# A change to a kernel

A Trainium2 kernel in Tile for eight cores. Each change is traced through the code before it is run; then its result is given, and at the end why.

## The inputs

From the reference program:

~~~python
kernel_name = 'mk_early_fusion_d1_tok_img512_r4_6033d2'
~~~

The reference program's inputs, by name, type and shape, before any split over the cores:

~~~text
x: bfloat16 [64, 3, 224, 224]
txt: bfloat16 [64, 128, 128]
L0_tok_W: bfloat16 [128, 2352]
L0_tok_b: bfloat16 [128]
L0_tok_class_token: bfloat16 [1, 128]
L0_tok_pos_embed: bfloat16 [65, 128]
L0_attn_W_qkv: bfloat16 [128, 256]
L0_attn_gn_qkv_scale: bfloat16 [256]
L0_attn_gn_qkv_bias: bfloat16 [256]
L0_attn_rel_emb: bfloat16 [32, 511]
L0_attn_gn_out_scale: bfloat16 [128]
L0_attn_gn_out_bias: bfloat16 [128]
L0_ffn_Wg: bfloat16 [128, 8]
L0_ffn_W1: bfloat16 [8, 128, 512]
L0_ffn_b1: bfloat16 [8, 512]
L0_ffn_W2: bfloat16 [8, 512, 128]
L0_ffn_b2: bfloat16 [8, 128]
~~~

## The kernel

This version passes the check below. Lines that stand in the diff are not repeated here, as marked.

~~~python
import numpy as np
import ml_dtypes
from concourse import mybir, bass
AF = mybir.ActivationFunctionType
ALU = mybir.AluOpType
AX = mybir.AxisListType
F32 = mybir.dt.float32
I32 = mybir.dt.int32
BF = mybir.dt.bfloat16
L = 193
NT = 25
LI = 200
TK = 97
def input_shard_spec():
    A = ("core_a", "core_b", "hbm")
    return {"x": (A, None, None, None), "txt": (A, None, None)}
def _consts():
    p = np.arange(128)[:, None]
    n = np.arange(128)[None, :]
    ident = (p == n).astype(np.float32)
# ... lines 21 to 31 stand in the diff
    cb = np.concatenate([ident, cmat, onesm, maskq, maskz, fold.reshape(128, 256), msub], axis=1)
    g8 = (p // 8 == n // 8) / 8.0
    g4 = (p // 4 == n // 4) / 4.0
    h = (n % 64) // 8
    d = n % 8
    selq = (p == h * 16 + 8 + d).astype(np.float32)
# ... lines 38 to 44 stand in the diff
    out = outs[0]
    V, S, G, T = nc.vector, nc.scalar, nc.gpsimd, nc.tensor
    cb_np, cf_np = _consts()
    cb_d = nc.inline_tensor(cb_np, name="cbf16")
    hot_np = np.zeros((8, 8, 128), np.float32)
    hot_np[np.arange(8), np.arange(8), 0] = 1.0
    hot_d = nc.inline_tensor(hot_np.astype(ml_dtypes.bfloat16), name="hotrow")
    cf_d = nc.inline_tensor(cf_np, name="cf32")
    with tc.sbuf_pool(name="cst", bufs=1) as cst, \
         tc.sbuf_pool(name="wk", bufs=1) as wk, \
         tc.tile_pool(name="dr", bufs=1, space=bass.MemoryType.DRAM) as dr, \
         tc.psum_pool(name="pa", bufs=3) as pa, \
         tc.psum_pool(name="ph", bufs=2) as ph, \
         tc.psum_pool(name="po", bufs=1) as po:
        def atile(shape, dt=F32):
            return pa.tile(shape, dt, name="a", tag="a")
        def htile(shape, dt=F32):
            return ph.tile(shape, dt, name="h", tag="h")
        su = wk
        t0_cm = tc.sbuf_pool(name="t0", bufs=1)
        t0 = t0_cm.__enter__()
        Wn = t0.tile([128, 2352], BF, name="Wn")
# ... lines 67 to 81 stand in the diff
        hot = t0.tile([8, 8, 128], BF, name="hot")
# ... lines 83 to 97 stand in the diff
        G.dma_start(out=pr[0:1, :], in_=ins["L0_tok_class_token"][:, :])
        G.dma_start(out=pr[1:2, :], in_=ins["L0_tok_b"][:].unsqueeze(0))
        for r, nm in ((2, "L0_attn_gn_qkv_scale"), (4, "L0_attn_gn_qkv_bias")):
            v = ins[nm][:].rearrange("(o h t) -> o h t", o=1, h=8)
            dst = pr[r:r + 1, :].rearrange("o (h t) -> o h t", h=8)
            G.dma_start(out=dst[:, :, 0:8], in_=v[:, :, 8:16])
            G.dma_start(out=dst[:, :, 8:16], in_=v[:, :, 0:8])
            G.dma_start(out=pr[r + 1:r + 2, :].rearrange("o (h t) -> o h t", h=8), in_=v[:, :, 16:32])
        G.dma_start(out=pr[6:7, :], in_=ins["L0_attn_gn_out_scale"][:].unsqueeze(0))
        G.dma_start(out=pr[7:8, :], in_=ins["L0_attn_gn_out_bias"][:].unsqueeze(0))
        G.dma_start(out=pr[8:16, :], in_=ins["L0_ffn_b2"][:, :])
# ... lines 109 to 122 stand in the diff
        onesm = cb[:, o:o + 128]; o += 128
        maskq = cb[:, o:o + 16]; o += 16
        maskz = cb[:, o:o + 32]; o += 32
# ... lines 126 to 133 stand in the diff
        G.memset(onec[:], 1.0)
        S.preload_act_table_set("natural_log_exp_and_others")
        eps5 = cst.tile([128, 1], F32, name="eps5")
# ... lines 137 to 154 stand in the diff
        wV = cst.tile([128, 8, 16], BF, name="wV")
        wQ = cst.tile([128, 8, 8], BF, name="wQ")
        wK = cst.tile([128, 8, 8], BF, name="wK")
        G.tensor_copy(wA[:, :, 0:8], wn[:, :, 8:16])
        G.tensor_copy(wA[:, :, 8:16], wn[:, :, 0:8])
        G.tensor_copy(wV[:], wn[:, :, 16:32])
        G.tensor_copy(wQ[:], wn[:, :, 0:8])
        G.tensor_copy(wK[:], wn[:, :, 8:16])
        scr = [dr.tile([2, 128, L], BF, name=f"scr{p}") for p in range(4)]
        PT = cst.tile([128, 16], F32, name="PT")
        posT = cst.tile([128, 65], F32, name="posT")
        ps = atile([128, 1024], BF)
        T.transpose(ps[:, 0:16], pr[:], ident[0:16, 0:16])
        T.transpose(ps[:, 16:81], pos[:], ident[0:65, 0:65])
        V.tensor_copy(PT[:], ps[:, 0:16])
        V.tensor_copy(posT[:], ps[:, 16:81])
        gos, gob = PT[:, 6:7], PT[:, 7:8]
        b2c = cst.tile([128, 1], F32, name="b2c")
        V.tensor_reduce(out=b2c[:], in_=PT[:, 8:16], axis=AX.X, op=ALU.add)
        V.tensor_scalar(out=b2c[:], in0=b2c[:], scalar1=2.0, scalar2=None, op0=ALU.mult)
        WT = su.tile([84, 28, 128], BF, name="WT")
        Wv = Wn[:].rearrange("h (q j) -> h q j", j=28)
        for k in range(2):
            wp = htile([128, 2, 1024], BF)
            for j in range(14):
                T.transpose(wp[0:84, j // 7, 128 * (j % 7):128 * (j % 7) + 128], Wv[:, :, 14 * k + j], ident)
            for q in range(2):
                eng = V.tensor_copy if q == 0 else S.copy
                eng(WT[:, 14 * k + 7 * q:14 * k + 7 * q + 7, :],
# ... lines 184 to 191 stand in the diff
            S.copy(h[:, :, 65:L], tp[:, 0:256].rearrange("p (b t) -> p b t", b=2))
            pt = atile([128, 2, 64])
            xv = xt[p % 2][:].rearrange("q b y (w j) -> q (b y) w j", j=28)
            for j in range(28):
                T.matmul(pt[:].rearrange("h b (y w) -> h (b y) w", w=8), lhsT=WT[:, j, :], rhs=xv[:, :, :, j],
                         start=(j == 0), stop=(j == 27))
            V.scalar_tensor_tensor(out=h[:, :, 1:65], in0=pt[:], scalar=PT[:, 1:2],
                                   in1=posT[:, 1:65].unsqueeze(1).to_broadcast([128, 2, 64]),
                                   op0=ALU.add, op1=ALU.mult)
            V.tensor_tensor(out=h[:, :, 0:1], in0=PT[:, 0:1].unsqueeze(1).to_broadcast([128, 2, 1]),
                            in1=posT[:, 0:1].unsqueeze(1).to_broadcast([128, 2, 1]), op=ALU.mult)
            yield
            hc = atile([128, 2, L])
            T.matmul(hc[:], lhsT=cmat, rhs=h[:, :, 0:L], start=True, stop=True)
            sq = su.tile([128, 2, L], BF, name="sq", tag="sq", bufs=1)
            S.activation(sq[:], hc[:], AF.Square)
            va = atile([128, 2, L])
            T.matmul(va[:], lhsT=onesm, rhs=sq[:], start=True, stop=True)
# ... lines 210 to 222 stand in the diff
                T.matmul(qk[64 * b:64 * b + 64, 1], lhsT=wK[:].rearrange("c h e -> c (h e)"), rhs=xl[:, b, ::-1], start=True, stop=True)
            st = wk.tile([128, 4, 6], F32, name="st", tag="st", bufs=2)
            mv = wk.tile([128, 4, 3], F32, name="mv", tag="mv", bufs=2)
            for k in range(4):
                V.bn_stats(out=st[:, k], in_=av[:, k // 2, L * (k % 2):L * (k % 2) + L])
            for k in range(4):
                V.bn_aggr(out=mv[:, k, 0:2], in_=st[:, k])
            V.tensor_tensor(out=mv[:, :, 2], in0=mv[:, :, 0], in1=mv[:, :, 0], op=ALU.mult)
            gp = atile([128, 64])
            T.matmul(gp[:, 0:12], lhsT=g8, rhs=mv[:].rearrange("p a b -> p (a b)"), start=True, stop=True)
            gs = wk.tile([128, 4, 3], F32, name="gs", tag="gs", bufs=2)
            V.tensor_copy(gs[:].rearrange("p a b -> p (a b)"), gp[:, 0:12])
            vg = wk.tile([128, 4], F32, name="vg", tag="vg", bufs=2)
            m2 = wk.tile([128, 4], F32, name="m2", tag="m2", bufs=2)
            V.tensor_tensor(out=m2[:], in0=gs[:, :, 0], in1=gs[:, :, 0], op=ALU.mult)
            V.tensor_tensor(out=vg[:], in0=gs[:, :, 1], in1=gs[:, :, 2], op=ALU.add)
            V.scalar_tensor_tensor(out=vg[:], in0=vg[:], scalar=1e-4, in1=m2[:], op0=ALU.add, op1=ALU.subtract)
            rsqrt(vg[:], 128, 4)
            ac = wk.tile([128, 4, 2], F32, name="ac", tag="ac", bufs=2)
            V.tensor_tensor(out=ac[:, :, 0].rearrange("p (k b) -> p k b", k=2), in0=vg[:].rearrange("p (k b) -> p k b", k=2),
                            in1=PT[:, 2:4].unsqueeze(2).to_broadcast([128, 2, 2]), op=ALU.mult)
            V.tensor_tensor(out=m2[:], in0=gs[:, :, 0], in1=ac[:, :, 0], op=ALU.mult)
            V.tensor_tensor(out=ac[:, :, 1].rearrange("p (k b) -> p k b", k=2),
                            in0=PT[:, 4:6].unsqueeze(2).to_broadcast([128, 2, 2]),
                            in1=m2[:].rearrange("p (k b) -> p k b", k=2), op=ALU.subtract)
            gq = atile([128, 64])
            T.matmul(gq[:, 0:4], lhsT=selq, rhs=ac[:, 0:2].rearrange("p a b -> p (a b)"), start=True, stop=True)
            T.matmul(gq[:, 4:8], lhsT=selk, rhs=ac[:, 0:2].rearrange("p a b -> p (a b)"), start=True, stop=True)
            aq = wk.tile([128, 2, 2], F32, name="aq", tag="aq", bufs=2)
            gqv = gq[:, 0:8].rearrange("p (q b c) -> p q b c", q=2, b=2)
            V.tensor_copy(aq[0:64], gqv[0:64, :, 0])
            V.tensor_copy(aq[64:128], gqv[64:128, :, 1])
            yield
            qn = su.tile([128, 2, L], BF, name="qn", tag="qn", bufs=2)
            for b in range(2):
# ... lines 258 to 265 stand in the diff
            vp = atile([128, 4, 128], BF)
            for b in range(2):
# ... lines 268 to 274 stand in the diff
            yield
        def fill(p):
            for s in range(8):
# ... lines 278 to 288 stand in the diff
            for g in range(13):
                n = min(2, NT - 2 * g)
                ps = atile([128, 2, L])
# ... lines 292 to 312 stand in the diff
                for k in range(n):
                    T.transpose(ep[:, k], E[:, 4 * q + k, 0:128], ident)
# ... lines 315 to 349 stand in the diff
            for b in range(2):
                av = atile([128, 256])
                avv = av[:, 0:LI].rearrange("p (s a) -> p a s", a=NT)
                for kc in range(2):
# ... lines 354 to 360 stand in the diff
                for hh in range(2):
                    for q in range(4):
                        for g in range(4):
                            bh = b * 8 + 2 * g + hh
                            T.matmul(avv[32 * g:32 * g + 32, :, 2 * q:2 * q + 2], lhsT=fold[:, q, hh],
                                     rhs=Z[:, :, 2 * bh:2 * bh + 2], start=False, stop=True,
                                     skip_group_check=True, tile_position=(0, 32 * g))
                V.tensor_tensor(out=O[:, b], in0=av[:, 0:LI], in1=RB[:, b], op=ALU.mult)
                V.bn_stats(out=st[:, b], in_=O[:, b, 0:L])
# ... lines 370 to 375 stand in the diff
            V.tensor_copy(gs[:].rearrange("p a b -> p (a b)"), gp[:, 0:6])
            vg = wk.tile([128, 2], F32, name="vg2", tag="vg2", bufs=2)
            m2 = wk.tile([128, 2], F32, name="m22", tag="m22", bufs=2)
            V.tensor_tensor(out=m2[:], in0=gs[:, :, 0], in1=gs[:, :, 0], op=ALU.mult)
            V.tensor_tensor(out=vg[:], in0=gs[:, :, 1], in1=gs[:, :, 2], op=ALU.add)
            V.scalar_tensor_tensor(out=vg[:], in0=vg[:], scalar=1e-4, in1=m2[:], op0=ALU.add, op1=ALU.subtract)
            rsqrt(vg[:], 128, 2)
            av_ = wk.tile([128, 2], F32, name="ga", tag="ga", bufs=2)
            cv_ = wk.tile([128, 2], F32, name="gc", tag="gc", bufs=2)
            V.tensor_scalar(out=av_[:], in0=vg[:], scalar1=gos, scalar2=None, op0=ALU.mult)
            V.tensor_tensor(out=m2[:], in0=gs[:, :, 0], in1=av_[:], op=ALU.mult)
            V.tensor_scalar(out=cv_[:], in0=m2[:], scalar1=-1.0, scalar2=gob, op0=ALU.mult, op1=ALU.add)
            yield
# ... lines 389 to 397 stand in the diff
                for k in range(2):
                    T.transpose(tp[0:TK, 2 * b + k], h2[:, b, k::2], ident)
                    T.matmul(lg[0:TK, 8 * (2 * b + k):8 * (2 * b + k) + 8], lhsT=h2[:, b, k::2], rhs=wgc[:], start=True, stop=True)
            st4 = wk.tile([128, 4, 6], F32, name="st4", tag="st4", bufs=2)
            mv4 = wk.tile([128, 4, 2], F32, name="mv4", tag="mv4", bufs=2)
            t8 = wk.tile([128, 4, 8], F32, name="t8", tag="t8", bufs=2)
            for k in range(4):
                V.bn_stats(out=st4[0:TK, k], in_=tp[0:TK, k])
            for k in range(4):
                V.bn_aggr(out=mv4[0:TK, k], in_=st4[0:TK, k])
            for k in range(4):
                V.max(out=t8[0:TK, k], in_=lg[0:TK, 8 * k:8 * k + 8])
            vv = wk.tile([128, 4], F32, name="vv", tag="vv", bufs=2)
            V.tensor_scalar(out=vv[0:TK], in0=mv4[0:TK, :, 1], scalar1=1e-5, scalar2=None, op0=ALU.add)
            rsqrt(vv[0:TK], TK, 4)
            dl = wk.tile([128, 4], F32, name="dl", tag="dl", bufs=2)
            V.tensor_tensor(out=dl[0:TK], in0=t8[0:TK, :, 0], in1=t8[0:TK, :, 1], op=ALU.subtract)
            V.tensor_tensor(out=dl[0:TK], in0=dl[0:TK], in1=vv[0:TK, 0:4], op=ALU.mult)
            th = wk.tile([128, 4], F32, name="th", tag="th", bufs=2)
            S.activation(th[0:TK], dl[0:TK], AF.Tanh, scale=0.5)
            rp = wk.tile([128, 2, 4], F32, name="rp", tag="rp", bufs=2)
            for i, sg in ((0, 0.5), (1, -0.5)):
                V.tensor_scalar(out=rp[0:TK, i], in0=th[0:TK], scalar1=sg, scalar2=0.5, op0=ALU.mult, op1=ALU.add)
            V.tensor_tensor(out=rp[0:TK], in0=rp[0:TK], in1=vv[0:TK, 0:4].unsqueeze(1).to_broadcast([TK, 2, 4]), op=ALU.mult)
            wi = wk.tile([128, 2, 4, 128], BF, name="wi", tag="wi", bufs=1)
            V.memset(wi[0:TK, :, :, 0:1], 1.0)
            for i in range(2):
# ... lines 425 to 430 stand in the diff
                    T.transpose(wtp[:, 4 * i + k, 0:TK], wi[0:TK, i, k], ident[0:TK, 0:TK])
            V.tensor_copy(wt[:].rearrange("p i (k t) -> p (i k) t", k=4), wtp[:, :, 0:TK])
            yield
        W1p = cst.tile([128, 8, 512], BF, name="W1p")
        wgc = cst.tile([128, 8], BF, name="wgc")
        def prep_ffn():
            for e in range(8):
                ps = atile([128, 512])
                T.matmul(ps[:], lhsT=msub, rhs=W1[:, e], start=True, stop=False)
                T.matmul(ps[:], lhsT=hot[:, e], rhs=b1[:], start=False, stop=True)
                S.copy(W1p[:, e], ps[:])
                yield
        NC4 = 4 * TK
        def ffn(p, wt, h2, snd):
            acc = po.tile([128, NC4], F32, name="acc", tag="o")
            pend = []
            def mm2():
                ft, srcs = pend.pop(0)
                for k, src in enumerate(srcs):
                    T.matmul(acc[:], lhsT=W2[:, ft], rhs=src, start=(ft == 0 and k == 0),
                             stop=(ft == 31 and k == len(srcs) - 1))
            for ft in range(32):
                hp = htile([128, 2, 512])
                for i in range(2):
                    T.matmul(hp[:, i, 0:NC4], lhsT=W1p[:, ft // 4, 128 * (ft % 4):128 * (ft % 4) + 128], rhs=wt[:, i], start=True, stop=True)
                if len(pend) > 2:
                    mm2()
                hb = ff.tile([128, 2, NC4], BF, name="hb", tag="hb", bufs=5)
                S.activation(hb[:], hp[:, :, 0:NC4], AF.Gelu)
                hs = ff.tile([128, NC4], BF, name="hs", tag="hs", bufs=5)
                G.tensor_tensor(out=hs[:], in0=hb[:, 0], in1=hb[:, 1], op=ALU.add)
                pend.append((ft, (hs[:],)))
                yield
            while pend:
                mm2()
            oT = ff.tile([128, 2, 2, TK], BF, name="oT", tag="oT", bufs=2)
            V.scalar_tensor_tensor(out=oT[:].rearrange("p b k t -> p (b k) t"), in0=acc[:].rearrange("p (k t) -> p k t", k=4), scalar=b2c[:],
                                   in1=h2p(h2),
                                   op0=ALU.add, op1=ALU.add)
            op = atile([128, 4, 128], BF)
            for k in range(4):
                T.transpose(op[0:TK, k], oT[:, k // 2, k % 2], ident)
            V.tensor_copy(snd[:], op[0:TK].rearrange("p k c -> p (k c)"))
            yield
        hperm = {}
        def h2p(h2):
            return hperm[id(h2)][:]
        def store(p, snd, rcv):
            with tc.collective(replica_groups=[list(range(8))], shared_outs=[rcv[:]], sems=1) as cc:
                (sem,) = cc.sems
                inc = cc.remote_dma_broadcast_einops(rcv[:], snd[:], remote_sem=sem, repeat="R p f -> S p R f")
                cc.wait_inc(sem, inc, acquire=[rcv[:]])
            ov = out[:].rearrange("(r q) t c -> q t r c", q=8)
            for b in range(2):
                src = rcv[:, :, 256 * b:256 * b + 256]
                dst = ov[2 * p + b]
                nc.sync.dma_start(out=dst[0:192].rearrange("(t k) r c -> t r k c", k=2).rearrange("t r k c -> t r (k c)"), in_=src[0:96])
                nc.sync.dma_start(out=dst[192:193], in_=src[96:97, :, 0:128])
        def run(*gens):
            gens = [iter(g) for g in gens]
            while gens:
                for g in list(gens):
                    try:
                        next(g)
                    except StopIteration:
                        gens.remove(g)
        def mix(main, side, ratio):
            acc = 0.0
            side_live = True
            for _ in main:
                acc += ratio
                while acc >= 1.0 and side_live:
                    acc -= 1.0
                    try:
                        next(side)
                    except StopIteration:
                        side_live = False
        h2s = [cst.tile([128, 2, 194], BF, name=f"h2_{p}") for p in range(3)]
        hps = [cst.tile([128, 4, TK], BF, name=f"hp_{p}") for p in range(3)]
# ... lines 510 to 556 stand in the diff
~~~

## The check

Each version is built for the chip and then run in the instruction-level simulator with its race detector on. The run must end, and the outputs must be finite and agree with the reference within bounds. A version can fail by a data race, a semaphore race, a deadlock, NaN or inf, wrong values, a read of memory that it has not written, or a refusal by the build. The simulator fills memory that was never written with NaN and refuses most reads of bytes that still belong to an earlier tile. Tile gives a tile its slot at its first write; tiles of one tag take their slots in the order in which the code first writes them, while other ready work may be reordered; a deadlock over slots is found when the kernel is built. The race detector takes semaphore waits and drains, with what follows from them, as order. Queue order serves between TensorE's matmuls and transposes, except in the row-tile case below; on another engine it does not order a compute instruction's write after an earlier compute instruction's read, whatever the distance. It also counts as data races, when nothing orders them, two engines on one PSUM bank and 32-partition quadrant, reads included; two matmuls from different row tiles of one tiling mode into one bank and quadrant; and two Pool instructions in which different Q7 cores both read or both write the same 16 partitions, the cores being counted from each operand's start partition. A wait on an engine's compute instruction covers its earlier compute instructions. Most reads of SBUF or PSUM bytes last written under another tensor's name are refused, padding included.

## Change 1, to the kernel above

~~~diff
--- before.py
+++ after.py
@@ -21,11 +21,11 @@
     cmat = ident - 1.0 / 128
     onesm = np.full((128, 128), 1.0 / 128, np.float32)
     maskq = (np.arange(16)[None, :] == p // 8).astype(np.float32)
-    maskz = ((p % 2) == (np.arange(32)[None, :] % 2)).astype(np.float32)
+    maskz = (((p % 32) // 16) == (np.arange(32)[None, :] % 2)).astype(np.float32)
     fold = np.zeros((128, 4, 2, 32), np.float32)
     r = np.arange(128)
     for hh in range(2):
-        fold[r, r // 32, hh, hh * 16 + (r % 32) // 2] = 1.0
+        fold[r, r // 32, hh, hh * 16 + r % 16] = 1.0
     msub = ident.copy()
     msub[0, :] = -1.0
     msub[:, 0] = 0.0
@@ -38,7 +38,8 @@
     selk = (p == h * 16 + d).astype(np.float32)
     selb = [(p // 8 == b * 8 + n // 16).astype(np.float32) for b in range(2)]
     masks = (np.arange(8)[None, :] == p % 8).astype(np.float32)
-    cf = np.concatenate([g8, g4, selq, selk] + selb + [masks], axis=1).astype(np.float32)
+    cf = np.concatenate([g8, g4, selq, selk], axis=1).astype(np.float32)
+    cb = np.concatenate([cb] + selb + [masks], axis=1)
     return cb.astype(ml_dtypes.bfloat16), cf
 def kernel(tc, ins, outs):
     nc = tc.nc
@@ -67,15 +68,15 @@
         xt = [su.tile([84, 2, 8, 224], BF, name=f"xt{p}") for p in range(2)]
         txt = su.tile([128, 8, 128], BF, name="txt")
         cb = cst.tile([128, cb_np.shape[1]], BF, name="cb")
-        cf = cst.tile([128, 776], F32, name="cf")
+        cf = cst.tile([128, 512], F32, name="cf")
         wn = cst.tile([128, 8, 32], BF, name="wn")
         pos = cst.tile([65, 128], BF, name="pos")
         pr = cst.tile([16, 128], BF, name="pr")
         RX = cst.tile([128, 217], BF, name="RX")
         RVa = t0.tile([128, 16, LI], BF, name="RVa")
         RVb = t0.tile([65, 16, LI], BF, name="RVb")
-        RV0 = cst.tile([128, 4, 16, 50], BF, name="RV0")
-        RV1 = cst.tile([65, 4, 16, 50], BF, name="RV1")
+        RV0 = cst.tile([128, 4, NT, 32], BF, name="RV0")
+        RV1 = cst.tile([65, 4, NT, 32], BF, name="RV1")
         W1 = t0.tile([128, 8, 512], BF, name="W1")
         W2 = cst.tile([128, 32, 128], BF, name="W2")
         b1 = t0.tile([8, 512], BF, name="b1")
@@ -83,15 +84,15 @@
         wg = cst.tile([128, 8], BF, name="wg")
         rel = ins["L0_attn_rel_emb"]
         nc.sync.dma_start(out=Wn[:], in_=ins["L0_tok_W"][:, :])
-        def load_x(p, eng):
+        def load_x(p, engs):
             for b in range(2):
                 for c in range(3):
-                    eng.dma_start(out=xt[p % 2][28 * c:28 * c + 28, b],
-                                  in_=ins["x"][2 * p + b, c].rearrange("(y i) w -> i y w", i=28))
+                    engs[b].dma_start(out=xt[p % 2][28 * c:28 * c + 28, b],
+                                      in_=ins["x"][2 * p + b, c].rearrange("(y i) w -> i y w", i=28))
         S.dma_start(out=cb[:], in_=cb_d[:, :])
-        load_x(0, nc.sync)
+        load_x(0, (nc.sync, S))
         S.dma_start(out=pos[:], in_=ins["L0_tok_pos_embed"][:, :])
-        S.dma_start(out=txt[:, 0:2], in_=ins["txt"][0:2].rearrange("b t c -> t b c"))
+        S.dma_start(out=txt[:], in_=ins["txt"][:].rearrange("b t c -> t b c"))
         S.dma_start(out=wn[:], in_=ins["L0_attn_W_qkv"][:].rearrange("c (h t) -> c h t", h=8))
         S.dma_start(out=cf[:], in_=cf_d[:, :])
         G.dma_start(out=wg[:], in_=ins["L0_ffn_Wg"][:, :])
@@ -109,14 +110,14 @@
         for s in range(8):
             S.dma_start(out=RX[16 * s:16 * s + 16, :],
                         in_=bass.AP(tensor=rel, offset=25 * s, ap=[[511, 16], [1, 217]]))
-        load_x(1, nc.sync)
-        nc.sync.dma_start(out=txt[:, 2:8], in_=ins["txt"][2:8].rearrange("b t c -> t b c"))
+        load_x(1, (nc.sync, nc.sync))
         nc.sync.dma_start(out=RVa[:], in_=bass.AP(tensor=rel, offset=16 * 511, ap=[[1, 128], [511, 16], [1, LI]]))
-        nc.sync.dma_start(out=RVb[:], in_=bass.AP(tensor=rel, offset=16 * 511 + 128, ap=[[1, 65], [511, 16], [1, LI]]))
-        nc.sync.dma_start(out=W1[:], in_=ins["L0_ffn_W1"][:].rearrange("e d f -> d e f"))
-        nc.sync.dma_start(out=b1[:], in_=ins["L0_ffn_b1"][:, :])
-        nc.sync.dma_start(out=hot[:], in_=hot_d[:, :, :])
-        nc.sync.dma_start(out=W2[:], in_=ins["L0_ffn_W2"][:].rearrange("e (k f) d -> f (e k) d", f=128))
+        def loads_b():
+            nc.sync.dma_start(out=RVb[:], in_=bass.AP(tensor=rel, offset=16 * 511 + 128, ap=[[1, 65], [511, 16], [1, LI]]))
+            nc.sync.dma_start(out=W1[:], in_=ins["L0_ffn_W1"][:].rearrange("e d f -> d e f"))
+            nc.sync.dma_start(out=b1[:], in_=ins["L0_ffn_b1"][:, :])
+            nc.sync.dma_start(out=hot[:], in_=hot_d[:, :, :])
+            nc.sync.dma_start(out=W2[:], in_=ins["L0_ffn_W2"][:].rearrange("e (k f) d -> f (e k) d", f=128))
         o = 0
         ident = cb[:, o:o + 128]; o += 128
         cmat = cb[:, o:o + 128]; o += 128
@@ -126,8 +127,8 @@
         fold = cb[:, o:o + 256].rearrange("p (q k m) -> p q k m", q=4, k=2); o += 256
         msub = cb[:, o:o + 128]; o += 128
         g8, g4, selq, selk = (cf[:, 128 * k:128 * k + 128] for k in range(4))
-        selb = [cf[:, 512:640], cf[:, 640:768]]
-        masks = cf[:, 768:776]
+        selb = [cb[:, o:o + 128], cb[:, o + 128:o + 256]]
+        masks = cb[:, o + 256:o + 264]
         nhalf = cst.tile([128, 4], F32, name="nhalf")
         G.memset(nhalf[:], -0.5)
         onec = cst.tile([128, 1], BF, name="onec")
@@ -137,18 +138,21 @@
         eps4 = cst.tile([128, 1], F32, name="eps4")
         G.memset(eps5[:], 1e-5)
         G.memset(eps4[:], 1e-4)
-        hT = [cst.tile([128, 2, 194], BF, name=f"hT{p}") for p in range(2)]
+        hT = [cst.tile([128, 2, 194], BF, name=f"hT{p}") for p in range(4)]
+        XL = [cst.tile([128, 2, L], BF, name=f"XL{p}") for p in range(4)]
         LREL = [cst.tile([128, 16, LI], BF, name=f"LREL{k}") for k in range(1)]
         LQK = [cst.tile([128, 16, LI], BF, name=f"LQK{p}") for p in range(1)]
-        QQ = [cst.tile([128, L], BF, name=f"QQ{p}") for p in range(2)]
-        KR = [cst.tile([128, L], BF, name=f"KR{p}") for p in range(2)]
-        VP0 = [cst.tile([128, 2, 8, 32], BF, name=f"VP0{p}") for p in range(2)]
-        VP1 = [cst.tile([65, 2, 8, 32], BF, name=f"VP1{p}") for p in range(2)]
+        maskqf = cst.tile([128, 16, L], BF, name="maskqf")
+        QQ = [cst.tile([128, L], BF, name=f"QQ{p}") for p in range(4)]
+        KR = [cst.tile([128, L], BF, name=f"KR{p}") for p in range(4)]
+        VP0 = [cst.tile([128, 2, 8, 32], BF, name=f"VP0{p}") for p in range(4)]
+        VP1 = [cst.tile([65, 2, 8, 32], BF, name=f"VP1{p}") for p in range(4)]
         for k in range(1):
             V.memset(LREL[k][:].rearrange("p a b -> p (a b)").bitcast(F32), 0.0)
-        for p in range(2):
+        for p in range(4):
             G.memset(VP0[p][:], 0.0)
             G.memset(VP1[p][:], 0.0)
+        for p in range(4):
             G.memset(hT[p][:, :, L:194], 0.0)
         G.memset(LQK[0][:, :, L:LI], 0.0)
         wA = cst.tile([128, 8, 16], BF, name="wA")
@@ -184,8 +188,8 @@
                     wp[0:84, q, 0:896].rearrange("p (j h) -> p j h", j=7))
         def rsqrt(v, np_, n):
             G.tensor_tensor(out=v, in0=v, in1=nhalf[0:np_, 0:n], op=ALU.pow)
-        def prep(p):
-            h = hT[p % 2]
+        def prep_a(p):
+            h = hT[p]
             tp = atile([128, 1024], BF)
             for b in range(2):
                 T.transpose(tp[:, 128 * b:128 * b + 128], txt[:, 2 * p + b, :], ident)
@@ -210,13 +214,16 @@
             rs = su.tile([128, 2, L], F32, name="rs", tag="rs", bufs=1)
             S.activation(rs[:], va[:], AF.Ln, bias=eps5[:])
             S.activation(rs[:], rs[:], AF.Exp, scale=-0.5)
-            xl = su.tile([128, 2, L], BF, name="xl", tag="xl", bufs=2)
+            xl = XL[p]
             V.tensor_tensor(out=xl[:], in0=hc[:], in1=rs[:], op=ALU.mult)
             yield
+        def prep_b(p):
+            xl = XL[p]
             av = htile([128, 2, 512])
             T.matmul(av[:, 0, 0:386].rearrange("p (b t) -> p b t", b=2), lhsT=wA[:].rearrange("c h e -> c (h e)"), rhs=xl[:], start=True, stop=True)
             T.matmul(av[:, 1, 0:386].rearrange("p (b t) -> p b t", b=2), lhsT=wV[:].rearrange("c h e -> c (h e)"), rhs=xl[:, :, ::-1], start=True, stop=True)
-            qk = atile([128, 2, L])
+            qk_ = htile([128, 2, 512])
+            qk = qk_[:, :, 0:L]
             for b in range(2):
                 T.matmul(qk[64 * b:64 * b + 64, 0], lhsT=wQ[:].rearrange("c h e -> c (h e)"), rhs=xl[:, b, :], start=True, stop=True)
             for b in range(2):
@@ -258,8 +265,8 @@
                 V.tensor_scalar(out=qn[:, b], in0=av[:, 0, L * b:L * b + L], scalar1=ac[:, b, 0:1], scalar2=ac[:, b, 1:2],
                                 op0=ALU.mult, op1=ALU.add)
             nc.sync.dma_start(out=scr[p][:].rearrange("b c t -> c b t"), in_=qn[:])
-            S.activation(QQ[p % 2][:], qk[:, 0], AF.Identity, bias=aq[:, 0, 1:2], scale=aq[:, 0, 0:1])
-            V.tensor_scalar(out=KR[p % 2][:], in0=qk[:, 1], scalar1=aq[:, 1, 0:1], scalar2=aq[:, 1, 1:2], op0=ALU.mult, op1=ALU.add)
+            S.activation(QQ[p][:], qk[:, 0], AF.Identity, bias=aq[:, 0, 1:2], scale=aq[:, 0, 0:1])
+            V.tensor_scalar(out=KR[p][:], in0=qk[:, 1], scalar1=aq[:, 1, 0:1], scalar2=aq[:, 1, 1:2], op0=ALU.mult, op1=ALU.add)
             vn = su.tile([128, 2, L], BF, name="vn", tag="vn", bufs=2)
             for b in range(2):
                 S.activation(vn[:, b], av[:, 1, L * b:L * b + L], AF.Identity, bias=ac[:, 2 + b, 1:2], scale=ac[:, 2 + b, 0:1])
@@ -268,7 +275,7 @@
                 T.transpose(vp[:, b], vn[:, b, 0:128], ident)
                 T.transpose(vp[0:65, 2 + b], vn[:, b, 128:L], ident)
             for b in range(2):
-                for (dst, src) in ((VP0[p % 2], vp[:, b]), (VP1[p % 2], vp[0:65, 2 + b])):
+                for (dst, src) in ((VP0[p], vp[:, b]), (VP1[p], vp[0:65, 2 + b])):
                     for hh in range(2):
                         V.tensor_copy(dst[:, b].rearrange("p (g k) m -> p g k m", k=2)[:, :, hh, 16 * hh:16 * hh + 16],
                                       src.rearrange("p (g k d) -> p g k d", k=2, d=16)[:, :, hh])
@@ -278,11 +285,15 @@
                 ni = min(25, L - 25 * s)
                 nc.sync.dma_start(out=LREL[0][16 * s:16 * s + 16, :, 25 * s:25 * s + ni],
                                   in_=scr[p][:, :, 25 * s:25 * s + ni].rearrange("b (h e) t -> e (b h) t", e=16))
-            G.tensor_tensor(out=LQK[0][:, :, 0:L], in0=QQ[p % 2][:].unsqueeze(1).to_broadcast([128, 16, L]),
-                            in1=maskq.unsqueeze(2).to_broadcast([128, 16, L]), op=ALU.mult)
-        for dst, src in ((RV0, RVa), (RV1, RVb)):
-            for q in range(4):
-                G.tensor_copy(dst[:, q], src[:, :, 50 * q:50 * q + 50])
+            V.tensor_tensor(out=LQK[0][:, :, 0:L], in0=QQ[p][:].unsqueeze(1).to_broadcast([128, 16, L]), in1=maskqf[:], op=ALU.mult)
+        G.tensor_copy(maskqf[:], maskq.unsqueeze(2).to_broadcast([128, 16, L]))
+        def relayout():
+            for dst, src in ((RV0, RVa), (RV1, RVb)):
+                for q in range(4):
+                    for k in range(2):
+                        G.tensor_copy(dst[:, q, :, 16 * k:16 * k + 16],
+                                      src[:, :, 50 * q + 25 * k:50 * q + 25 * k + 25].rearrange("j d a -> j a d"))
+                    yield
         def attn_logits(p, LS):
             lrel = LREL[0][:].rearrange("p n i -> p (n i)").rearrange("p (n a) -> p n a", a=NT)
             lqk = LQK[0][:].rearrange("p n i -> p (n i)").rearrange("p (n a) -> p n a", a=NT)
@@ -292,21 +303,32 @@
                 for k in range(n):
                     a = 2 * g + k
                     T.matmul(ps[:, k], lhsT=lrel[:, :, a], rhs=RX[:, a:a + L], start=True, stop=False)
-                    T.matmul(ps[:, k], lhsT=lqk[:, :, a], rhs=KR[p % 2][:], start=False, stop=True)
+                    T.matmul(ps[:, k], lhsT=lqk[:, :, a], rhs=KR[p][:], start=False, stop=True)
                 mx = wk.tile([128, 2], F32, name="mx", tag="mx", bufs=3)
                 V.tensor_reduce(out=mx[:, 0:n], in_=ps[:, 0:n], axis=AX.X, op=ALU.max)
                 V.tensor_tensor(out=LS[:, 2 * g:2 * g + n], in0=ps[:, 0:n],
                                 in1=mx[:, 0:n].unsqueeze(2).to_broadcast([128, n, L]), op=ALU.subtract)
                 yield
         def attn_exp(LS, E):
-            S.activation(E[:].rearrange("p a j -> p (a j)"), LS[:].rearrange("p a j -> p (a j)"), AF.Exp)
-        rv0 = [RV0[:, q].rearrange("p d u -> p (d u)").rearrange("p (n a) -> p n a", a=NT) for q in range(4)]
-        rv1 = [RV1[:, q].rearrange("p d u -> p (d u)").rearrange("p (n a) -> p n a", a=NT) for q in range(4)]
+            for lo, hi in ((0, 13), (13, NT)):
+                S.activation(E[:, lo:hi].rearrange("p a j -> p (a j)"), LS[:, lo:hi].rearrange("p a j -> p (a j)"), AF.Exp)
         def attn_out(p, E, h2, wt):
             ET0 = wk.tile([128, NT, 128], BF, name="ET0", tag="ET0")
             ET1 = wk.tile([65, NT, 128], BF, name="ET1", tag="ET1")
             Z = wk.tile([128, NT, 32], BF, name="Z", tag="Z")
             RB = wk.tile([128, 2, LI], F32, name="RB", tag="RB")
+            def wve(q):
+                n = min(4, NT - 4 * q)
+                wp = atile([128, 4, 32])
+                for a in range(4 * q, 4 * q + n):
+                    for rv, et in ((RV0, ET0), (RV1, ET1)):
+                        mv_ = et[:, a].rearrange("p (n s) -> p n s", s=8)
+                        for g in range(4):
+                            T.matmul(wp[32 * g:32 * g + 32, a - 4 * q].rearrange("p (n k) -> p n k", k=2), lhsT=rv[:, g, a],
+                                     rhs=mv_[:, :, 2 * g:2 * g + 2], start=(et is ET0), stop=True,
+                                     skip_group_check=True, tile_position=(0, 32 * g))
+                V.tensor_tensor(out=Z[:, 4 * q:4 * q + n], in0=wp[:, 0:n],
+                                in1=maskz.unsqueeze(1).to_broadcast([128, n, 32]), op=ALU.mult)
             for q in range(7):
                 n = min(4, NT - 4 * q)
                 ep = atile([128, 8, 128], BF)
@@ -315,35 +337,28 @@
                     T.transpose(ep[0:65, 4 + k], E[:, 4 * q + k, 128:L], ident)
                 V.tensor_copy(ET0[:, 4 * q:4 * q + n], ep[:, 0:n])
                 V.tensor_copy(ET1[:, 4 * q:4 * q + n], ep[0:65, 4:4 + n])
+                if q >= 2:
+                    wve(q - 2)
                 yield
-                if q not in (3, 6):
-                    continue
-                a0, n = (0, 16) if q == 3 else (16, NT - 16)
-                wp = atile([128, 16, 32])
-                for a in range(a0, a0 + n):
-                    for rv, et in ((rv0, ET0), (rv1, ET1)):
-                        mv_ = et[:, a].rearrange("p (n s) -> p n s", s=8)
-                        for g in range(4):
-                            T.matmul(wp[32 * g:32 * g + 32, a - a0].rearrange("p (n k) -> p n k", k=2), lhsT=rv[g][:, :, a],
-                                     rhs=mv_[:, :, 2 * g:2 * g + 2], start=(et is ET0), stop=True,
-                                     skip_group_check=True, tile_position=(0, 32 * g))
-                V.tensor_tensor(out=Z[:, a0:a0 + n], in0=wp[:, 0:n],
-                                in1=maskz.unsqueeze(1).to_broadcast([128, n, 32]), op=ALU.mult)
-                yield
+            wve(5)
+            yield
+            wve(6)
+            yield
             sm = atile([128, 2, 256])
             for a in range(NT):
                 T.matmul(sm[:, 0, a:a + 1], lhsT=ET0[:, a], rhs=onec[:], start=True, stop=False)
                 T.matmul(sm[:, 0, a:a + 1], lhsT=ET1[:, a], rhs=onec[0:65], start=False, stop=True)
             rr = wk.tile([128, NT], F32, name="rr", tag="rr", bufs=2)
             V.reciprocal(out=rr[:], in_=sm[:, 0, 0:NT])
-            rm = wk.tile([128, 8, NT], F32, name="rm", tag="rm", bufs=1)
+            rm = wk.tile([128, 8, NT], BF, name="rm", tag="rm", bufs=1)
             G.tensor_tensor(out=rm[:], in0=rr[:].unsqueeze(1).to_broadcast([128, 8, NT]),
                             in1=masks.unsqueeze(2).to_broadcast([128, 8, NT]), op=ALU.mult)
+            yield
             rb = atile([128, 2, 256])
             for b in range(2):
                 T.matmul(rb[:, b, 0:LI], lhsT=selb[b], rhs=rm[:].rearrange("p s a -> p (s a)"), start=True, stop=True)
             S.copy(RB[:], rb[:, :, 0:LI])
-            yield
+            yield 'av'
             st = wk.tile([128, 2, 6], F32, name="st2", tag="st2", bufs=2)
             mv = wk.tile([128, 2, 3], F32, name="mv2", tag="mv2", bufs=2)
             O = wk.tile([128, 2, LI], F32, name="O", tag="O", bufs=1)
@@ -354,7 +369,7 @@
                     for hh in range(2):
                         for g in range(4):
                             h = 2 * g + hh
-                            lhsT, src = (VP0[p % 2][:, b, h], ET0) if kc == 0 else (VP1[p % 2][:, b, h], ET1)
+                            lhsT, src = (VP0[p][:, b, h], ET0) if kc == 0 else (VP1[p][:, b, h], ET1)
                             T.matmul(avv[32 * g:32 * g + 32], lhsT=lhsT, rhs=src[:, :, 8 * (b * 8 + h):8 * (b * 8 + h) + 8],
                                      start=(kc == 0 and hh == 0), stop=True,
                                      skip_group_check=True, tile_position=(0, 32 * g))
@@ -370,6 +385,7 @@
                 V.bn_aggr(out=mv[:, b, 0:2], in_=st[:, b])
                 yield
             V.tensor_tensor(out=mv[:, :, 2], in0=mv[:, :, 0], in1=mv[:, :, 0], op=ALU.mult)
+            yield 'gap'
             gp = atile([128, 64])
             T.matmul(gp[:, 0:6], lhsT=g4, rhs=mv[:].rearrange("p a b -> p (a b)"), start=True, stop=True)
             gs = wk.tile([128, 2, 3], F32, name="gs2", tag="gs2", bufs=2)
@@ -389,9 +405,10 @@
             tmp = wk.tile([128, 2, L], F32, name="tmp", tag="tmp", bufs=1)
             for b in range(2):
                 V.tensor_scalar(out=tmp[:, b], in0=O[:, b, 0:L], scalar1=av_[:, b:b + 1], scalar2=cv_[:, b:b + 1], op0=ALU.mult, op1=ALU.add)
-            V.tensor_tensor(out=h2[:, :, 0:L], in0=tmp[:], in1=hT[p % 2][:, :, 0:L], op=ALU.add)
+            V.tensor_tensor(out=h2[:, :, 0:L], in0=tmp[:], in1=hT[p][:, :, 0:L], op=ALU.add)
             V.memset(h2[:, :, L:194], 0.0)
-            yield
+            for _ in range(4):
+                yield 'gap'
             tp = atile([128, 4, 128], BF)
             lg = atile([128, 64])
             for b in range(2):
@@ -425,6 +442,8 @@
                 for k in range(4):
                     V.tensor_scalar(out=wi[0:TK, i, k, 1:128], in0=tp[0:TK, k, 1:128], scalar1=mv4[0:TK, k, 0:1],
                                     scalar2=rp[0:TK, i, k:k + 1], op0=ALU.subtract, op1=ALU.mult)
+            for _ in range(4):
+                yield 'gap'
             wtp = atile([128, 8, TK + 1], BF)
             for i in range(2):
                 for k in range(4):
@@ -510,47 +529,71 @@
         wts = [cst.tile([128, 2, NC4], BF, name=f"wt_{p}") for p in range(3)]
         for k in range(3):
             hperm[id(h2s[k])] = hps[k]
-        def attn(p):
-            LS = wk.tile([128, NT, L], F32, name="LS", tag="LS")
-            E = wk.tile([128, NT, L], BF, name="E", tag="E")
-            yield from attn_logits(p, LS)
-            attn_exp(LS, E)
-            yield
-            if p:
-                if p < 3:
-                    load_x(p + 1, nc.sync)
-                    yield from prep(p + 1)
-                    fill(p + 1)
-                    yield
-            yield from attn_out(p, E, h2s[p % 3], wts[p % 3])
+        Ls, Es = {}, {}
+        def logits(p):
+            Ls[p] = wk.tile([128, NT, L], F32, name="LS", tag="LS")
+            yield from attn_logits(p, Ls[p])
+        def expo(p):
+            Es[p] = wk.tile([128, NT, L], BF, name="E", tag="E")
+            attn_exp(Ls[p], Es[p])
+            yield
+        def rest(p):
+            yield from attn_out(p, Es[p], h2s[p % 3], wts[p % 3])
             h2 = h2s[p % 3]
             for b in range(2):
                 G.tensor_copy(hps[p % 3][:, 2 * b:2 * b + 2, :], h2[:, b].rearrange("p (t k) -> p k t", k=2))
             done.add(p)
             yield
+        def seq(*gens):
+            for g in gens:
+                yield from g
+        def filler(p):
+            fill(p)
+            yield
+        def alt(g, k):
+            for x in g:
+                yield x
+                if x == 'av':
+                    break
+            live = [g, k]
+            while live:
+                for y in list(live):
+                    try:
+                        yield next(y)
+                    except StopIteration:
+                        live.remove(y)
         done = set()
         ps = atile([128, 64])
         T.matmul(ps[:, 0:8], lhsT=cmat, rhs=wg[:], start=True, stop=True)
         V.tensor_copy(wgc[:], ps[:, 0:8])
-        run(prep(0))
+        run(prep_a(0))
+        load_x(2, (nc.sync, nc.sync))
+        run(prep_b(0))
+        run(prep_a(1))
+        load_x(3, (nc.sync, nc.sync))
         fill(0)
-        run(attn(0))
-        run(prep_ffn())
+        loads_b()
+        run(prep_b(1))
+        run(prep_a(2))
+        run(seq(logits(0), expo(0)), seq(prep_b(2), prep_a(3), prep_b(3)), relayout())
+        run(rest(0), seq(filler(1), prep_ffn()))
         t0_cm.__exit__(None, None, None)
         ff_cm = tc.sbuf_pool(name="ff", bufs=1, reuse_waits="tile")
         ff = ff_cm.__enter__()
         def chain():
-            yield from prep(1)
-            fill(1)
-            yield
+            yield from logits(1)
             for p in range(1, 4):
-                yield from attn(p)
+                yield from expo(p)
+                if p < 3:
+                    fill(p + 1)
+                    yield
+                yield from (alt(rest(p), logits(p + 1)) if p < 3 else rest(p))
         side = chain()
         for p in range(4):
             while p not in done:
                 next(side)
             snd = ff.tile([TK, 512], BF, name="snd", tag="snd", bufs=2)
-            mix(ffn(p, wts[p % 3], h2s[p % 3], snd), side, 1.5)
+            mix(ffn(p, wts[p % 3], h2s[p % 3], snd), side, (1.4, 1.4, 1.2, 1)[p])
             rcv = ff.tile([TK, 8, 512], BF, name="rcv", tag="rcv", bufs=2)
             store(p, snd, rcv)
         ff_cm.__exit__(None, None, None)
~~~

### Trace

1. Hunks in order.
- `maskz` and `fold` take the layout 16k+d.
- `selb` and `masks` move from `cf` (776→512 columns, F32) into `cb` (BF).
- `RV0`/`RV1` become [.,4,25,32].
- `load_x` takes a pair of queues. `txt` loads whole. `loads_b()` defers RVb, W1, b1, hot and W2.
- `hT`, `QQ`, `KR`, `VP0`, `VP1` go from 2 to 4. `XL` (4) and `maskqf` are new.
- `prep` splits into `prep_a`/`prep_b`, and `qk` moves from tag a to tag h.
- `fill` multiplies on VectorE with `maskqf`. `relayout()` becomes a generator.
- The exp is split in two. `wve(q)` uses [128,4,32] tiles of tag a. `rm` becomes BF. 'av' and 'gap' yields appear.
- The driver is rebuilt with `logits`, `expo`, `rest`, `alt`, `seq`; the mix ratios change.

2. Constants. The old `cb` has 128·3+16+32+256+128 = 816 columns. The new one appends 128+128+8, giving 1080. After `msub`, o = 816, so `selb` takes 816:944 and 944:1072, and `masks` 1072:1080. `cf` is 4·128 = 512, as its tile says. All indices agree.

3. Does the relayout still pair with mask and fold? The old flat index d·50+u, split as n·25+a, gives n = 2d+u//25: output row 2d+k within 32, hence mask p%2 and fold (r%32)//2. The new write `dst[:, q, :, 16 * k:16 * k + 16]` from columns 50q+25k+a, "j d a -> j a d", puts d at 16k+d. For r = 32g+16+5: k = 1 by (p%32)//16, and d = r%16 = 5. Fold then sends it to hh·16+5. For q = 3, k = 1, the source columns are 175:200 of LI = 200, in bounds. All 32 columns of every (q,a) are written, in both RV0 and RV1 (65 partitions on both sides).

4. Is every moved load ahead of its readers in the code? `loads_b()` runs before the `run` holding `relayout()` (RVb) and before `prep_ffn` (W1, b1, hot) and `ffn` (W2). `maskqf` is copied when the helpers are defined, ahead of `fill(0)`. `load_x(2)` overwrites xt[0] after `prep_a(0)` has issued its matmuls; `load_x(3)` overwrites xt[1] after `prep_a(1)`; `prep_a(2)` and `prep_a(3)` follow. All are tile accesses, so dependencies are recorded. Closed.

5. Per-p buffers. `prep_a(p)` writes hT[p] columns 0:193, and the memset covers 193:194 for all four. XL[p] is fully written by one tensor_tensor before `prep_b(p)`. VP0/VP1 are zeroed for four p. QQ[p] and KR[p] are written in `prep_b(p)`, and `fill(1)` comes after `prep_b(1)`; fill(2), fill(3) come after the block running prep_b(2) and prep_b(3). scr[p] is written in the same `prep_b(p)`. No unwritten read.

6. PSUM slots. Banks: 3 + 2·2 + 1 = 8. Could `prep_b` starve on tag h? `av` and `qk_` are two tiles for two slots, and no third h tile is created while both live: prep_b(2), prep_a(3), prep_b(3) are chained by `seq`, logits and relayout use none, and `ffn` starts later. `qk = qk_[:, :, 0:L]` puts q in one bank and k in the next; the matmuls for b = 0 and b = 1 hit partitions 0:64 and 64:128. ScalarE reads qk[:,0] and VectorE qk[:,1], now in different banks. Closed.

7. Tag a, three slots. The interleaved generators matter only if a tile lives across a yield while its release needs a later a tile. `ps` in logits is consumed before its yield. `hc`/`va` sit between yields with two slots held, the third free. `gp`, `gq` end in copies before the yield; `vp` likewise. `sm` is read by the reciprocal before the new yield. `rb` is copied by S before 'av'. `av` is read before its yield. `tp` and `lg` are consumed by wi before the 'gap' yields, and `wtp` comes after. No cycle.

8. `wve`. For q = 0 the main loop issues wve at q = 2, after ET0/ET1 columns 0:4 were copied; at q = 6 it does wve(4), then 5 and 6. wve(6): n = min(4, 25−24) = 1, column 24. ET columns 24 came at q = 6. Accumulation: for each a and each quadrant g, ET0 has start, ET1 has not. The next a's start clears the bits of the bank on that quadrant but, as the Trainium skill's PSUM page says, not the data; the previous a's pair is already complete. Output quadrants 32g differ by column tile, row position is 0 throughout. Z columns 0:25 are all written before the fold matmuls.

9. Operands. `rm` BF with `selb` BF is a same-width matmul. `rm` is a GpSimd product in SBUF with BF output; 1/sum rounds by at most 2^-9 relative, a uniform row scale close to the bf16 rounding already used for E and VP. The VectorE LQK product has both inputs in SBUF at partition 0, so the start-quadrant hazard on the VectorE page does not arise. GpSimd copies start at partition 0, so the same cores own the same partitions.

10. Driver. In `alt`, the break on 'av' leaves g referenced, so it resumes. logits(p+1) writes the single LS after expo(p) has been issued, and reads LREL/LQK filled by fill(p+1), itself after logits(p). expo(p+1) writes E only after rest(p). For p = 0, logits(0), expo(0), then rest(0) beside filler(1); logits(1) opens the chain. Does rest(3) touch slot 0 of h2s/wts before ffn(0) is issued in full? One p costs about 40 steps, logits(1) 13, so rest(3) starts near step 93. ffn(0) advances about 46, the wait for done{1} brings it to about 50, and rest(3) falls within or after ffn(1). Closed.

11. Space. cst sums to about 80 KB, wk to about 83 KB, ff to about 32 KB (t0 29 KB). Total is about 195 KB against about 213 KB usable (208 KiB), over 5 KiB clear. t0 is left only after prep_ffn and relayout are issued.

12. The riskiest new accesses are the reindexed RV/fold/maskz triple and `qk_` in tag h. The first is closed by `fold[r, r // 32, hh, hh * 16 + r % 16]` matching the 16k+d write, the second by the `seq` that keeps one prep_b alive at a time. No fault stands; a residual doubt is the rounding of `rm`. The forecast is a pass.

Verdict before the run: it passes the check (chance of passing: 86 in 100).

### Result

The version passed the check.

## Why change 1 passed

A near version read memory that it had not written, or went out of bounds:

~~~text
concourse.bass_interp.WorkerFailure: Worker process crashed during simulation: 1 (exit code 1), 2 (exit code 1), 3 (exit code 1), 4 (exit code 1), 5 (exit code 1), 6 (exit code 1), 7 (exit code 1), 8 (exit code 1)
Worker 1 raised RuntimeError: Attempt to read data for sbuf tensor RV0_126 (id: 18) accessed memory that's uninitialized
(The other workers' errors are in this exception's `raised`, and on stderr.)
~~~

From that version to this one:

~~~diff
--- before.py
+++ after.py
@@ -112,13 +112,11 @@
                         in_=bass.AP(tensor=rel, offset=25 * s, ap=[[511, 16], [1, 217]]))
         load_x(1, (nc.sync, nc.sync))
+        nc.sync.dma_start(out=RVa[:], in_=bass.AP(tensor=rel, offset=16 * 511, ap=[[1, 128], [511, 16], [1, LI]]))
         def loads_b():
-            nc.sync.dma_start(out=RVa[:], in_=bass.AP(tensor=rel, offset=16 * 511, ap=[[1, 128], [511, 16], [1, LI]]))
             nc.sync.dma_start(out=RVb[:], in_=bass.AP(tensor=rel, offset=16 * 511 + 128, ap=[[1, 65], [511, 16], [1, LI]]))
             nc.sync.dma_start(out=W1[:], in_=ins["L0_ffn_W1"][:].rearrange("e d f -> d e f"))
             nc.sync.dma_start(out=b1[:], in_=ins["L0_ffn_b1"][:, :])
             nc.sync.dma_start(out=hot[:], in_=hot_d[:, :, :])
-            load_x(2, (nc.sync, nc.sync))
             nc.sync.dma_start(out=W2[:], in_=ins["L0_ffn_W2"][:].rearrange("e (k f) d -> f (e k) d", f=128))
-            load_x(3, (nc.sync, nc.sync))
         o = 0
         ident = cb[:, o:o + 128]; o += 128
@@ -146,11 +144,11 @@
         LQK = [cst.tile([128, 16, LI], BF, name=f"LQK{p}") for p in range(1)]
         maskqf = cst.tile([128, 16, L], BF, name="maskqf")
-        QQ = [cst.tile([128, L], BF, name=f"QQ{p}") for p in range(2)]
-        KR = [cst.tile([128, L], BF, name=f"KR{p}") for p in range(2)]
-        VP0 = [cst.tile([128, 2, 8, 32], BF, name=f"VP0{p}") for p in range(2)]
-        VP1 = [cst.tile([65, 2, 8, 32], BF, name=f"VP1{p}") for p in range(2)]
+        QQ = [cst.tile([128, L], BF, name=f"QQ{p}") for p in range(4)]
+        KR = [cst.tile([128, L], BF, name=f"KR{p}") for p in range(4)]
+        VP0 = [cst.tile([128, 2, 8, 32], BF, name=f"VP0{p}") for p in range(4)]
+        VP1 = [cst.tile([65, 2, 8, 32], BF, name=f"VP1{p}") for p in range(4)]
         for k in range(1):
             V.memset(LREL[k][:].rearrange("p a b -> p (a b)").bitcast(F32), 0.0)
-        for p in range(2):
+        for p in range(4):
             G.memset(VP0[p][:], 0.0)
             G.memset(VP1[p][:], 0.0)
@@ -225,5 +223,6 @@
             T.matmul(av[:, 0, 0:386].rearrange("p (b t) -> p b t", b=2), lhsT=wA[:].rearrange("c h e -> c (h e)"), rhs=xl[:], start=True, stop=True)
             T.matmul(av[:, 1, 0:386].rearrange("p (b t) -> p b t", b=2), lhsT=wV[:].rearrange("c h e -> c (h e)"), rhs=xl[:, :, ::-1], start=True, stop=True)
-            qk = atile([128, 2, L])
+            qk_ = htile([128, 2, 512])
+            qk = qk_[:, :, 0:L]
             for b in range(2):
                 T.matmul(qk[64 * b:64 * b + 64, 0], lhsT=wQ[:].rearrange("c h e -> c (h e)"), rhs=xl[:, b, :], start=True, stop=True)
@@ -267,6 +266,6 @@
                                 op0=ALU.mult, op1=ALU.add)
             nc.sync.dma_start(out=scr[p][:].rearrange("b c t -> c b t"), in_=qn[:])
-            S.activation(QQ[p % 2][:], qk[:, 0], AF.Identity, bias=aq[:, 0, 1:2], scale=aq[:, 0, 0:1])
-            V.tensor_scalar(out=KR[p % 2][:], in0=qk[:, 1], scalar1=aq[:, 1, 0:1], scalar2=aq[:, 1, 1:2], op0=ALU.mult, op1=ALU.add)
+            S.activation(QQ[p][:], qk[:, 0], AF.Identity, bias=aq[:, 0, 1:2], scale=aq[:, 0, 0:1])
+            V.tensor_scalar(out=KR[p][:], in0=qk[:, 1], scalar1=aq[:, 1, 0:1], scalar2=aq[:, 1, 1:2], op0=ALU.mult, op1=ALU.add)
             vn = su.tile([128, 2, L], BF, name="vn", tag="vn", bufs=2)
             for b in range(2):
@@ -277,5 +276,5 @@
                 T.transpose(vp[0:65, 2 + b], vn[:, b, 128:L], ident)
             for b in range(2):
-                for (dst, src) in ((VP0[p % 2], vp[:, b]), (VP1[p % 2], vp[0:65, 2 + b])):
+                for (dst, src) in ((VP0[p], vp[:, b]), (VP1[p], vp[0:65, 2 + b])):
                     for hh in range(2):
                         V.tensor_copy(dst[:, b].rearrange("p (g k) m -> p g k m", k=2)[:, :, hh, 16 * hh:16 * hh + 16],
@@ -287,5 +286,5 @@
                 nc.sync.dma_start(out=LREL[0][16 * s:16 * s + 16, :, 25 * s:25 * s + ni],
                                   in_=scr[p][:, :, 25 * s:25 * s + ni].rearrange("b (h e) t -> e (b h) t", e=16))
-            V.tensor_tensor(out=LQK[0][:, :, 0:L], in0=QQ[p % 2][:].unsqueeze(1).to_broadcast([128, 16, L]), in1=maskqf[:], op=ALU.mult)
+            V.tensor_tensor(out=LQK[0][:, :, 0:L], in0=QQ[p][:].unsqueeze(1).to_broadcast([128, 16, L]), in1=maskqf[:], op=ALU.mult)
         G.tensor_copy(maskqf[:], maskq.unsqueeze(2).to_broadcast([128, 16, L]))
         def relayout():
@@ -305,5 +304,5 @@
                     a = 2 * g + k
                     T.matmul(ps[:, k], lhsT=lrel[:, :, a], rhs=RX[:, a:a + L], start=True, stop=False)
-                    T.matmul(ps[:, k], lhsT=lqk[:, :, a], rhs=KR[p % 2][:], start=False, stop=True)
+                    T.matmul(ps[:, k], lhsT=lqk[:, :, a], rhs=KR[p][:], start=False, stop=True)
                 mx = wk.tile([128, 2], F32, name="mx", tag="mx", bufs=3)
                 V.tensor_reduce(out=mx[:, 0:n], in_=ps[:, 0:n], axis=AX.X, op=ALU.max)
@@ -371,5 +370,5 @@
                         for g in range(4):
                             h = 2 * g + hh
-                            lhsT, src = (VP0[p % 2][:, b, h], ET0) if kc == 0 else (VP1[p % 2][:, b, h], ET1)
+                            lhsT, src = (VP0[p][:, b, h], ET0) if kc == 0 else (VP1[p][:, b, h], ET1)
                             T.matmul(avv[32 * g:32 * g + 32], lhsT=lhsT, rhs=src[:, :, 8 * (b * 8 + h):8 * (b * 8 + h) + 8],
                                      start=(kc == 0 and hh == 0), stop=True,
@@ -569,9 +568,14 @@
         V.tensor_copy(wgc[:], ps[:, 0:8])
         run(prep_a(0))
+        load_x(2, (nc.sync, nc.sync))
         run(prep_b(0))
+        run(prep_a(1))
+        load_x(3, (nc.sync, nc.sync))
         fill(0)
         loads_b()
-        run(seq(logits(0), expo(0)), seq(prep_a(1), prep_a(2), prep_a(3)))
-        run(rest(0), seq(relayout(), prep_ffn(), prep_b(1), filler(1)))
+        run(prep_b(1))
+        run(prep_a(2))
+        run(seq(logits(0), expo(0)), seq(prep_b(2), prep_a(3), prep_b(3)), relayout())
+        run(rest(0), seq(filler(1), prep_ffn()))
         t0_cm.__exit__(None, None, None)
         ff_cm = tc.sbuf_pool(name="ff", bufs=1, reuse_waits="tile")
@@ -582,5 +586,4 @@
                 yield from expo(p)
                 if p < 3:
-                    yield from prep_b(p + 1)
                     fill(p + 1)
                     yield
~~~

It holds because `RV0` and `RV1` are fully written, in code order, before `wve` reads them. Tile derives waits from earlier accesses in the code, so a read written ahead of its writer waits for nothing.

In this version `relayout()` runs beside `seq(logits(0), expo(0))`. `run` drains every generator before returning, so all four `q` and both `k` copies are traced before `run(rest(0), seq(filler(1), prep_ffn()))` reaches `wve(0)`.

The near version ran `run(rest(0), seq(relayout(), prep_ffn(), prep_b(1), filler(1)))`. There `run` gives each generator one step per round. `rest(0)` yields after q = 0 and q = 1, so `relayout()` has traced only `dst[:, 0]` and `dst[:, 1]` of `RV0`. In its third step `rest(0)` issues `wve(0)`, whose `g` loop reads `rv[:, g, a]` for g = 0 to 3; `RV0[:, 2]` and `RV0[:, 3]` have no writer yet, nor has any of `RV1`. The message names `RV0_126` as uninitialized, which fits; the exact instruction is likely the g = 2 matmul. The rule comes from the message and the dependency tracking in the code's order.

On a chip. No chip run of this version is shown, and a pass in the simulator leaves that open.

The trace in hindsight. Step 3 shows that every element is written, but not when; step 4 orders RVb's load before `relayout()` and leaves out the order of `relayout()` against `rest(0)`, which decides the case. Its pass was reached without that check.

Step 9 is false in one number: bf16 keeps eight significant bits, so rounding to nearest costs up to 2^-8 relative, not 2^-9.

Step 11's totals and step 10's step counts are estimates; the build's acceptance settles the space. The pass settles the `rm` rounding within the check's bounds. Step 7 says that `wi` consumes `lg`; its reader is `V.max`, which likewise stands before the 'gap' yields, so the conclusion is unchanged.

To carry over. When producers and consumers become interleaved generators, step the driver round by round and confirm that each slice a consumer reads has been issued by its producer in an earlier turn.
